# Pre-layernorm ReLU graph attention layer with residual add, over 32 batches

A Trainium2 kernel in raw Bass, and a series of changes to it. Each change is traced through the code, then its result is given.

The kernel walks 32 batches in slots from -1 to 31. Slots 2 to 29 sit in a Fori of two slots per trip, and slot s finishes batch s while it prepares batches s + 1 and s + 2. The sync engine loads x into three rotating parts of x_sb, spreads the q row and the attention a and b rows through DRAM into rows, and stores the results. The vector engine, gpsimd and the scalar engine normalize x into fp16 high and low halves. The tensor engine multiplies these by adj.T and the q and k vectors into psY, and later multiplies y by the attention tiles into psO. The scalar and vector engines build each attention tile in att_steps as a maximum of two scaled exponential rows, and they finish with relu and the residual add. All order between engines comes from counted semaphores, most with a fixed number of increments per batch.

## The reference

~~~python
import numpy as np
import jax
import jax.numpy as jnp
def _softmax(x, axis=-1):
    return jax.nn.softmax(x, axis=axis)
def _gelu(x):
    return jax.nn.gelu(x, approximate=True)
def _silu(x):
    return jax.nn.silu(x)
def _sigmoid(x):
    return jax.nn.sigmoid(x)
def _layernorm(x, axis=-1, eps=1e-5):
    m = jnp.mean(x, axis=axis, keepdims=True)
    v = jnp.var(x, axis=axis, keepdims=True)
    return (x - m) / jnp.sqrt(v + eps)
def _scatter_add(tgt, idx, src, axis=0):
    return tgt.at[idx].add(src)
def _segment_sum(src, seg, n):
    return jax.ops.segment_sum(src, seg, n)
kernel_name = 'mk_adj_preln_d1_adj_1024_567e30'
def setup_inputs(seed: int = 0):
    np.random.seed(seed)
    _w = jnp.asarray
    def _rec_inputs():
        import jax
        import jax.numpy as jnp
        _gk = jax.random.key(seed)
        x = -0.0003929 + 0.9999 * jax.random.normal(jax.random.fold_in(_gk, 1), (32, 512, 1024), jnp.float32)
        _a = jax.random.bernoulli(jax.random.fold_in(_gk, 2), 0.0625, (512, 512))
        _a = jnp.logical_or(_a, jnp.swapaxes(_a, -1, -2))
        _a = jnp.logical_or(_a, jnp.eye(512, dtype=bool))
        _af = _a.astype(jnp.float32)
        _af = _af * jax.random.uniform(jax.random.fold_in(_gk, 3), (512, 512), jnp.float32, 0.05, 0.198159)
        adj = _af
        return x, adj
    x, adj = _rec_inputs()
    def _L0_gnn_setup():
        import jax, jax.numpy as jnp
        import numpy as np
        NEG_SLOPE = 0.01
        key = jax.random.key(seed)
        k1, k2, k3, k4, k5 = jax.random.split(key, 5)
        B, C, N, O = (32, 512, 1024, 512)
        x = jax.random.normal(k1, (B, C, N), dtype=jnp.float32)
        wq = jax.random.normal(k2, (C,), dtype=jnp.float32) * (1.0 / np.sqrt(C))
        wk = jax.random.normal(k3, (C,), dtype=jnp.float32) * (1.0 / np.sqrt(C))
        wm = jax.random.normal(k4, (O, C), dtype=jnp.float32) * (1.0 / np.sqrt(C))
        bm = jax.random.normal(k5, (O,), dtype=jnp.float32) * 0.01
        return {'x': x, 'wq': wq, 'wk': wk, 'wm': wm, 'bm': bm}
    _L0_gnn_all = _L0_gnn_setup()
    _L0_gnn_in = {k: v for k, v in _L0_gnn_all.items() if k in ('wq', 'wk', 'bm', )}
    del _L0_gnn_all
    return {
        "x": x,
        "adj": adj,
        "L0_gnn_wq": _L0_gnn_in["wq"],
        "L0_gnn_wk": _L0_gnn_in["wk"],
        "L0_gnn_bm": _L0_gnn_in["bm"],
    }
def reference(x, adj, L0_gnn_wq, L0_gnn_wk, L0_gnn_bm):
    import jax
    import jax.numpy as jnp
    def _L0_gnn_ref(x, wq, wk, wm, bm):
        import jax, jax.numpy as jnp
        import numpy as np
        NEG_SLOPE = 0.01
        q = jnp.einsum('c,bcn->bn', wq, x)
        k = jnp.einsum('c,bcn->bn', wk, x)
        scores = q[:, None, :] + k[:, :, None]
        scores = jnp.where(scores > 0, scores, NEG_SLOPE * scores)
        att = jax.nn.softmax(scores, axis=-1)
        agg = jnp.einsum('bcn,bmn->bcm', x, att)
        out = jnp.einsum('oc,bcm->bom', wm, agg) + bm[None, :, None]
        return jax.nn.relu(out)
    h = jnp.maximum(_layernorm(x, axis=-1), 0.0)
    x = x + _L0_gnn_ref(h, L0_gnn_wq, L0_gnn_wk, adj, L0_gnn_bm)
    return x
_drawn_inputs = setup_inputs
def setup_inputs(seed=0):
    import zlib
    import numpy as np
    out = dict(_drawn_inputs(seed))
    spreads = {}
    factors = {'L0_gnn_wq': 8.0, 'L0_gnn_wk': 8.0, 'L0_gnn_bm': 8.0}
    for name, (base, spread) in spreads.items():
        noise = np.random.default_rng([zlib.crc32(name.encode()), seed]).standard_normal(out[name].shape)
        drawn = base * np.exp(spread * noise) if base else spread * noise
        out[name] = jnp.asarray(drawn.astype(out[name].dtype))
    for name, factor in factors.items():
        out[name] = (out[name] * factor).astype(out[name].dtype)
    return out
~~~

## The kernel

This version passes the check below.

~~~python
import concourse.bass as bass
from concourse import mybir
from contextlib import ExitStack
def preln_graph_attention_kernel(
    nc: bass.Bass,
    x: bass.AP,
    adj: bass.AP,
    wq: bass.AP,
    wk: bass.AP,
    bm: bass.AP,
    out: bass.AP,
):
    f32, f16, bf16, u32 = mybir.dt.float32, mybir.dt.float16, mybir.dt.bfloat16, mybir.dt.uint32
    ALU = mybir.AluOpType
    ACT = mybir.ActivationFunctionType
    AX = mybir.AxisListType
    NB, C, N = x.shape
    O = adj.shape[0]
    P = 128
    CT, OT, NT = C // P, O // P, N // P
    MH = 512
    HALVES = N // MH
    GROUPS = HALVES * OT
    XS = 3
    OB = 4
    WC = O + 2
    WB = WC // 2
    EPS = 1e-5
    SLOPE = 0.01
    ATT_SCALE = 2.0 ** 15
    Z_CAP = 80.0
    MIN_SCALE = 2.0 ** -120
    EXPONENT_BITS = 0x7F800000
    q_dram = nc.dram_tensor("q_row", [N], f32).ap()
    ab_dram = nc.dram_tensor("ab_rows", [2, N], f32).ap()
    ctx = ExitStack()
    with ctx:
        def sb(name, shape, dt):
            return ctx.enter_context(nc.sbuf_tensor(name, shape, dt))
        def sem(name):
            return ctx.enter_context(nc.semaphore(name))
        x_sb = sb("x_sb", [P, XS, CT, N], f32)
        h_sb = sb("h_sb", [P, 2, CT, N], f16)
        y_sb = sb("y_sb", [P, 2, 2, NT, WC], f16)
        att_sb = sb("att_sb", [P, 2, 2, NT, N], f16)
        w_sb = sb("w_sb", [P, 2, CT, WC], f16)
        rows = sb("rows", [P, 2, N], f32)
        xn = sb("xn", [P, 2, N], f32)
        att_a = sb("att_a", [P, 2, N], f32)
        att_f = sb("att_f", [P, 2, N], f32)
        unused = sb("unused", [P, 2, N], bf16)
        stats = sb("stats", [P, CT, 2, 6], f32)
        mean_var = sb("mean_var", [P, CT, 2], f32)
        var_eps = sb("var_eps", [P, CT], f32)
        minus_half = sb("minus_half", [P, CT], f32)
        minus_one = sb("minus_one", [P, CT], f32)
        three_halves = sb("three_halves", [P, CT], f32)
        eps = sb("eps", [P, CT], f32)
        rs0 = sb("rs0", [P, CT], f32)
        rs1 = sb("rs1", [P, CT], f32)
        rs2 = sb("rs2", [P, CT], f32)
        rs3 = sb("rs3", [P, CT], f32)
        rstd = sb("rstd", [P, CT], f32)
        shift = sb("shift", [P, CT], f32)
        qk_col = sb("qk_col", [P, 2, 2, NT], f32)
        qmax = sb("qmax", [P, 3], f32)
        z_col = sb("z_col", [P, 2, NT], f32)
        r_col = sb("r_col", [P, NT], f32)
        e_col = sb("e_col", [P, 2, NT], f32)
        den = sb("den", [P, NT], f32)
        rden = sb("rden", [P, NT], f32)
        ab_col = sb("ab_col", [P, 2, NT], f32)
        bias = sb("bias", [P, OT], f32)
        out_scale = sb("out_scale", [P, OT], f32)
        qk_scale = sb("qk_scale", [P, 2], f32)
        prep = att_sb[:, 0, :, :, :].rearrange("p a t m -> p (a t m)").bitcast(f32)
        adj_f = prep[:, 0:OT * C].rearrange("p (o c) -> p o c", o=OT)
        adj_s = prep[:, OT * C:2 * OT * C].rearrange("p (o c) -> p o c", o=OT)
        qk_all = prep[:, 2 * OT * C:2 * OT * C + 2 * C].rearrange("p (j c) -> p j c", j=2)
        at = 2 * OT * C + 2 * C
        ident = prep[:, at:at + P]
        qk_w = prep[:, at + P:at + P + 2 * CT].rearrange("p (j c) -> p j c", j=2)
        qk_ws = prep[:, at + P + 8:at + P + 8 + 2 * CT].rearrange("p (j c) -> p j c", j=2)
        amax = prep[:, at + P + 16:at + P + 22]
        amax_g = prep[:, at + P + 24:at + P + 30]
        pow2 = prep[:, at + P + 32:at + P + 38]
        inv2 = prep[:, at + P + 40:at + P + 46]
        h_one = att_sb[:, 1, :, 0:CT, :]
        psY = ctx.enter_context(nc.psum_tensor("psY", [P, 2, 2, 512], f32))
        psO = ctx.enter_context(nc.psum_tensor("psO", [P, OB, MH], f32))
        x_loaded = [[sem(f"x_loaded{o}_{p}") for p in range(2)] for o in range(CT)]
        x_stored = [sem(f"x_stored{o}") for o in range(OT)]
        s_adj = [sem(f"adj_loaded{o}") for o in range(OT)]
        s_w = sem("vectors_loaded")
        s_prep = sem("prep_step")
        s_ident = sem("ident_ready")
        s_const = sem("const_ready")
        s_wT = sem("adj_transposed")
        s_whi = sem("w_hi_ready")
        s_w_ready = sem("w_ready")
        s_stats = sem("stats_ready")
        s_mv = sem("mean_var_ready")
        s_rs = sem("rstd_step")
        s_rstd = sem("rstd_ready")
        s_xn = sem("xn_ready")
        s_hhi = sem("h_hi_ready")
        s_h = sem("h_ready")
        s_ydone = sem("y_done")
        s_yhi = sem("y_hi_ready")
        s_y = sem("y_ready")
        s_qk = sem("qk_ready")
        s_qout = sem("q_in_dram")
        s_qbc = sem("q_spread")
        s_qmax = sem("qmax_step")
        s_z = sem("z_step")
        s_e = sem("e_ready")
        s_den = sem("den_ready")
        s_rden = sem("rden_ready")
        s_ab = sem("ab_ready")
        s_about = sem("ab_in_dram")
        s_abbc = sem("ab_spread")
        s_a = sem("att_a_ready")
        s_af = sem("att_f_ready")
        s_ahi = sem("att_hi_ready")
        s_att = sem("att_ready")
        s_odone = sem("out_done")
        s_relu = sem("relu_ready")
        s_added = sem("residual_added")
        block = ctx.enter_context(nc.Block())
        def slots(eng, slot):
            for s in (-1, 0, 1):
                slot(s, s % 2)
            with eng.Fori(0, (NB - 4) // 2) as i:
                for par in range(2):
                    slot(eng.snap(2 * i + (2 + par)), par)
            for s in (NB - 2, NB - 1):
                slot(s, s % 2)
        def ahead(s):
            return NB - 1 - s if isinstance(s, int) else 2
        def is_slot(s, *which):
            return isinstance(s, int) and s in which
        def tiles_before(b):
            return 0 if is_slot(b, 0, 1) else NT // 2
        def x_tile(b, o, lo=0, hi=N):
            if isinstance(b, int):
                return x_sb[:, b % XS, o, lo:hi]
            return x_sb[:, bass.ds(b, 1), o, lo:hi]
        def x_slot(eng, b):
            return b if isinstance(b, int) else eng.snap(b % XS)
        def h_of(b):
            return h_one if is_slot(b, 1) else h_sb
        def flat(b, ap):
            return ap if isinstance(b, int) else ap.rearrange("p (a n) -> p a n", a=1)
        @block.sync
        def _(sp):
            for o in range(OT):
                sp.dma_start(adj_f[:, o, :], adj[o * P:(o + 1) * P, :]).then_inc(s_adj[o], 16)
            def load_x(b, par, stored):
                xs = x_slot(sp, b)
                for o in range(CT):
                    if not is_slot(b, 0, 1, 2):
                        sp.wait_ge(x_stored[o], stored)
                    src = x[b, o * P:(o + 1) * P, :] if isinstance(b, int) else \
                        x[bass.ds(b, 1), o * P:(o + 1) * P, :].rearrange("b p n -> p b n")
                    sp.dma_start(x_tile(xs, o), src).then_inc(x_loaded[o][par], 16)
            load_x(0, 0, 0)
            load_x(1, 1, 0)
            def slot(s, par):
                xs = None if is_slot(s, -1) else x_slot(sp, s)
                if ahead(s) >= 2 and not is_slot(s, -1):
                    load_x(s + 2, par, s * 16)
                if ahead(s) >= 1:
                    sp.wait_ge(s_qk, s + 2)
                    sp.dma_start(q_dram.rearrange("(p t) -> p t", t=NT), qk_col[:, 1 - par, 0, :]).then_inc(s_qout, 16)
                    if not is_slot(s, -1):
                        sp.wait_ge(s_att, (s + 1) * NT)
                        sp.nop(nofuse=True)
                    sp.wait_ge(s_qout, (s + 2) * 16)
                    sp.dma_start(rows[:, 0, :], q_dram.rearrange("(a n) -> a n", a=1).broadcast_to([P, N]))\
                      .then_inc(s_qbc, 16)
                    sp.wait_ge(s_ab, s + 2)
                    sp.dma_start(ab_dram.rearrange("j (p t) -> p j t", t=NT), ab_col[:, :, :]).then_inc(s_about, 16)
                    sp.wait_ge(s_about, (s + 2) * 16)
                    sp.dma_start(rows[:, :, :],
                                 ab_dram.rearrange("(a j) n -> a j n", a=1).broadcast_to([P, 2, N]))\
                      .then_inc(s_abbc, 16)
                if not is_slot(s, -1):
                    for o in range(OT):
                        sp.wait_ge(s_added, s * GROUPS + (CT + GROUPS - OT + o + 1))
                        dst = out[s, o * P:(o + 1) * P, :] if isinstance(s, int) else \
                            out[bass.ds(s, 1), o * P:(o + 1) * P, :].rearrange("b p n -> p b n")
                        sp.dma_start(dst, x_tile(xs, o)).then_inc(x_stored[o], 16)
            slots(sp, slot)
            for o in range(OT):
                sp.wait_ge(x_stored[o], 16 * NB)
        @block.gpsimd
        def _(pool):
            nc.gpsimd.memset(ident, 0.0).then_inc(s_ident, 1)
            nc.gpsimd.memset(minus_half[:, :], -0.5)
            nc.gpsimd.memset(minus_one[:, :], -1.0)
            nc.gpsimd.memset(three_halves[:, :], 1.5)
            nc.gpsimd.memset(eps[:, :], EPS).then_inc(s_const, 1)
            pool.wait_ge(s_ident, 1)
            nc.gpsimd.affine_select(out=ident, in_=ident, compare_op=ALU.not_equal, fill=1.0, base=0,
                                    pattern=[[-1, P]], channel_multiplier=1).then_inc(s_ident, 1)
            pool.wait_ge(s_const, 1)
            def inverse_root(b):
                STEPS = 8
                pool.wait_ge(s_mv, b + 1)
                nc.gpsimd.tensor_tensor(var_eps[:, :], mean_var[:, :, 1], eps[:, :], ALU.add).then_inc(s_rs, 1)
                pool.wait_ge(s_rs, b * STEPS + 1)
                nc.gpsimd.tensor_tensor(rs0[:, :], var_eps[:, :], minus_half[:, :], ALU.pow).then_inc(s_rs, 1)
                pool.wait_ge(s_rs, b * STEPS + 2)
                nc.gpsimd.tensor_tensor(rs1[:, :], var_eps[:, :], rs0[:, :], ALU.mult).then_inc(s_rs, 1)
                pool.wait_ge(s_rs, b * STEPS + 3)
                nc.gpsimd.tensor_tensor(rs2[:, :], rs1[:, :], rs0[:, :], ALU.mult).then_inc(s_rs, 1)
                pool.wait_ge(s_rs, b * STEPS + 4)
                nc.gpsimd.tensor_tensor(rs3[:, :], rs2[:, :], minus_half[:, :], ALU.mult).then_inc(s_rs, 1)
                pool.wait_ge(s_rs, b * STEPS + 5)
                nc.gpsimd.tensor_tensor(rs1[:, :], rs3[:, :], three_halves[:, :], ALU.add).then_inc(s_rs, 1)
                pool.wait_ge(s_rs, b * STEPS + 6)
                nc.gpsimd.tensor_tensor(rstd[:, :], rs1[:, :], rs0[:, :], ALU.mult).then_inc(s_rs, 1)
                pool.wait_ge(s_rs, b * STEPS + 7)
                nc.gpsimd.tensor_tensor(rs3[:, :], mean_var[:, :, 0], rstd[:, :], ALU.mult).then_inc(s_rs, 1)
                pool.wait_ge(s_rs, b * STEPS + 8)
                nc.gpsimd.tensor_tensor(shift[:, :], rs3[:, :], minus_one[:, :], ALU.mult).then_inc(s_rstd, 1)
            inverse_root(0)
            def slot(s, par):
                if ahead(s) >= 2:
                    inverse_root(s + 2)
            slots(pool, slot)
        @block.scalar
        def _(act):
            for j, w in enumerate((wq, wk)):
                act.dma_start(qk_all[:, j, :], w.rearrange("(a c) -> a c", a=1).broadcast_to([P, C])).then_inc(s_w, 16)
            for j, w in enumerate((wq, wk)):
                act.dma_start(qk_w[:, j, :], w.rearrange("(t p) -> p t", p=P), allow_slow_non_contiguous=True)\
                   .then_inc(s_w, 16)
            act.dma_start(bias[:, :], bm.rearrange("(t p) -> p t", p=P), allow_slow_non_contiguous=True)\
               .then_inc(s_w, 16)
            for c in range(CT):
                act.wait_ge(s_wT, CT)
                nc.scalar.activation(w_sb[:, 0, c, 0:O], psO[:, c, :], ACT.Copy).then_inc(s_whi, 1)
            def h_hi(b, o, xs):
                if o == 0:
                    act.wait_ge(s_rstd, b + 1)
                if not is_slot(b, 0, 1):
                    act.wait_ge(s_h, b * CT + (o - 1))
                    nc.scalar.activation(flat(b, xn[:, o % 2, :]), x_tile(xs, o), ACT.Identity,
                                         bias=shift[:, o:o + 1], scale=rstd[:, o:o + 1]).then_inc(s_xn, 1)
                nc.scalar.activation(flat(b, h_of(b)[:, 0, o, :]), x_tile(xs, o), ACT.Relu,
                                     bias=shift[:, o:o + 1], scale=rstd[:, o:o + 1]).then_inc(s_hhi, 1)
            def exps(b, par):
                q = qk_col[:, par, 0, :]
                act.wait_ge(s_z, b * 2 + 2)
                nc.scalar.activation(rows[:, 1, :], rows[:, 0, :], ACT.Exp, bias=qmax[:, 2:3], scale=SLOPE)
                nc.scalar.activation(r_col[:, :], z_col[:, 1, :], ACT.Exp)
                nc.scalar.activation(rows[:, 0, :], rows[:, 0, :], ACT.Exp, bias=qmax[:, 1:2]).then_inc(s_e, 1)
                nc.scalar.activation(e_col[:, 0, :], q, ACT.Exp, bias=qmax[:, 1:2])
                nc.scalar.activation(e_col[:, 1, :], q, ACT.Exp, bias=qmax[:, 2:3], scale=SLOPE).then_inc(s_e, 1)
            def att_a_part(b, par, t):
                if t == 0:
                    act.wait_ge(s_e, b * 2 + 2)
                    act.wait_ge(s_abbc, b * 16 + 16)
                if not (is_slot(b, 0) and t < 2):
                    act.wait_ge(s_af, b * NT + (t - 1))
                nc.scalar.activation(att_a[:, t % 2, :], rows[:, 0, :], ACT.Copy,
                                     scale=e_col[:, 0, t:t + 1]).then_inc(s_a, 1)
            def att_hi(b, par, t):
                act.wait_ge(s_af, b * NT + (t + 1))
                nc.scalar.activation(att_sb[:, par, 0, t, :], att_f[:, t % 2, :], ACT.Copy).then_inc(s_ahi, 1)
            def att_steps(b, par, lo, hi):
                for t in range(lo, hi, 2):
                    for step in (att_a_part, att_hi):
                        for u in (t, t + 1):
                            step(b, par, u)
                            yield
            def y_hi(b, par, t):
                act.wait_ge(s_ydone, b * NT + (t + 1))
                nc.scalar.activation(y_sb[:, par, 0, t, :].rearrange("p (j c) -> p j c", j=2),
                                     psY[:, t % 2, :, 0:WB], ACT.Copy).then_inc(s_yhi, 1)
            def relu(s, g):
                act.wait_ge(s_odone, s * GROUPS + (g + 1))
                nc.scalar.activation(psO[:, g % OB, :], psO[:, g % OB, :], ACT.Relu,
                                     bias=bias[:, g % OT:g % OT + 1],
                                     scale=out_scale[:, g % OT:g % OT + 1]).then_inc(s_relu, 1)
            for o in range(CT):
                h_hi(0, o, 0)
            def slot(s, par):
                if is_slot(s, -1):
                    for t in range(NT):
                        y_hi(0, 0, t)
                        if t >= 4:
                            h_hi(1, t - 4, 1)
                    return
                steps = att_steps(s, par, tiles_before(s), NT)
                for t in range(NT if ahead(s) >= 1 else 0):
                    if is_slot(s, 0) and t == 2:
                        exps(0, 0)
                    if not is_slot(s, 0):
                        next(steps, None)
                        if tiles_before(s) == 0:
                            next(steps, None)
                    y_hi(s + 1, 1 - par, t)
                for _ in steps:
                    pass
                xs = x_slot(act, s + 2) if ahead(s) >= 2 else None
                relu(s, 0)
                if is_slot(s, 0):
                    for g in (1, 2, 3):
                        relu(s, g)
                    for o in range(CT):
                        h_hi(2, o, xs)
                    relu(s, 4)
                    exps(1, 1)
                else:
                    if ahead(s) >= 1:
                        exps(s + 1, 1 - par)
                    relu(s, 1)
                    if ahead(s) >= 2:
                        h_hi(s + 2, 0, xs)
                        h_hi(s + 2, 1, xs)
                    relu(s, 2)
                    if ahead(s) >= 2:
                        h_hi(s + 2, 2, xs)
                        h_hi(s + 2, 3, xs)
                    relu(s, 3)
                    relu(s, 4)
                if ahead(s) >= 1:
                    steps = att_steps(s + 1, 1 - par, 0, tiles_before(s + 1))
                    for _ in range(4):
                        next(steps, None)
                    relu(s, 5)
                    for _ in steps:
                        pass
                else:
                    relu(s, 5)
                relu(s, 6)
                relu(s, 7)
            slots(act, slot)
        @block.vector
        def _(dve):
            def layer_stats(b, par, o, xs):
                dve.wait_ge(x_loaded[o][par], b * 8 + (16 - 8 * par))
                for j in range(2):
                    step = nc.vector.bn_stats(stats[:, o, j, :], x_tile(xs, o, j * 512, (j + 1) * 512))
                if o < CT - 1:
                    return
                step.then_inc(s_stats, 1)
                dve.wait_ge(s_stats, b + 1)
                dve.nop(nofuse=True)
                for o in range(CT):
                    step = nc.vector.bn_aggr(mean_var[:, o, :], stats[:, o, :, :].rearrange("p a b -> p (a b)"))
                step.then_inc(s_mv, 1)
            def layer_norm(b, o):
                if o == 0:
                    dve.wait_ge(s_rstd, b + 1)
                if not (b == 0 and o < 2):
                    dve.wait_ge(s_h, b * CT + (o - 1))
                nc.vector.tensor_scalar(xn[:, o % 2, :], x_tile(b, o), mean_var[:, o, 0:1], rstd[:, o:o + 1],
                                        ALU.subtract, ALU.mult).then_inc(s_xn, 1)
            def h_lo(b, o):
                dve.wait_ge(s_xn, b * CT + (o + 1))
                dve.wait_ge(s_hhi, b * CT + (o + 1))
                nc.vector.scalar_tensor_tensor(h_of(b)[:, 1, o, :], xn[:, o % 2, :], 0.0,
                                               h_of(b)[:, 0, o, :], ALU.max, ALU.subtract).then_inc(s_h, 1)
            for o in range(OT):
                dve.wait_ge(s_adj[o], 16)
                nc.vector.reduce_max(amax[:, o:o + 1], adj_f[:, o, :], AX.X, apply_absolute_value=True)
            dve.wait_ge(s_w, 16 * 5)
            for j in range(2):
                step = nc.vector.reduce_max(amax[:, OT + j:OT + j + 1], qk_all[:, j, :], AX.X,
                                            apply_absolute_value=True)
            step.then_inc(s_prep, 1)
            dve.wait_ge(s_prep, 1)
            nc.vector.tensor_scalar(amax_g, amax, MIN_SCALE, None, ALU.max).then_inc(s_prep, 1)
            dve.wait_ge(s_prep, 2)
            nc.vector.tensor_scalar(pow2.bitcast(u32), amax_g.bitcast(u32), EXPONENT_BITS, None,
                                    ALU.bitwise_and).then_inc(s_prep, 1)
            dve.wait_ge(s_prep, 3)
            nc.vector.reciprocal(inv2, pow2).then_inc(s_prep, 1)
            nc.vector.tensor_scalar(out_scale[:, :], pow2[:, 0:OT], 1.0 / ATT_SCALE, None, ALU.mult)
            nc.vector.tensor_copy(qk_scale[:, :], pow2[:, OT:OT + 2])
            dve.wait_ge(s_prep, 4)
            for o in range(OT):
                nc.vector.tensor_scalar(adj_s[:, o, :], adj_f[:, o, :], inv2[:, o:o + 1], None, ALU.mult)
            for j in range(2):
                step = nc.vector.tensor_scalar(qk_ws[:, j, :], qk_w[:, j, :], inv2[:, OT + j:OT + j + 1], None,
                                               ALU.mult)
            step.then_inc(s_prep, 1)
            dve.wait_ge(s_prep, 5)
            w_vec = [w_sb[:, i, :, O:WC].rearrange("p c j -> p j c") for i in range(2)]
            nc.vector.tensor_copy(w_vec[0], qk_ws).then_inc(s_prep, 1)
            layer_stats(0, 0, 0, 0)
            dve.wait_ge(s_prep, 6)
            nc.vector.tensor_tensor(w_vec[1], qk_ws, w_vec[0], ALU.subtract)
            for o in range(1, CT):
                layer_stats(0, 0, o, 0)
            for c in range(CT):
                dve.wait_ge(s_whi, c + 1)
                nc.vector.tensor_tensor(w_sb[:, 1, c, 0:O], psO[:, c, :], w_sb[:, 0, c, 0:O], ALU.subtract)\
                  .then_inc(s_added, 1)
            for o in (0, 2):
                for step in (layer_norm, h_lo):
                    step(0, o)
                    step(0, o + 1)
            def y_lo(b, par, t):
                dve.wait_ge(s_yhi, b * NT + (t + 1))
                step = nc.vector.tensor_tensor(qk_col[:, par, :, t], psY[:, t % 2, 1, WB - 2:WB], qk_scale[:, :],
                                               ALU.mult)
                if t == NT - 1:
                    step.then_inc(s_qk, 1)
                nc.vector.tensor_tensor(y_sb[:, par, 1, t, :].rearrange("p (j c) -> p j c", j=2),
                                        psY[:, t % 2, :, 0:WB],
                                        y_sb[:, par, 0, t, :].rearrange("p (j c) -> p j c", j=2),
                                        ALU.subtract).then_inc(s_y, 1)
            def q_max(b, par):
                dve.wait_ge(s_qbc, b * 16 + 16)
                nc.vector.reduce_max(qmax[:, 0:1], rows[:, 0, :], AX.X).then_inc(s_qmax, 1)
                dve.wait_ge(s_qmax, b + 1)
                nc.vector.tensor_scalar(z_col[:, 0, :], qk_col[:, par, 1, :], qmax[:, 0:1], 1.0 - SLOPE,
                                        ALU.add, ALU.mult).then_inc(s_z, 1)
                nc.vector.tensor_scalar(qmax[:, 1:2], qmax[:, 0:1], -1.0, None, ALU.mult)
                nc.vector.tensor_scalar(qmax[:, 2:3], qmax[:, 0:1], -SLOPE, None, ALU.mult)
                dve.wait_ge(s_z, b * 2 + 1)
                nc.vector.tensor_scalar(z_col[:, 1, :], z_col[:, 0, :], Z_CAP, None, ALU.min).then_inc(s_z, 1)
            def denominator(b, t):
                if t == 0:
                    dve.wait_ge(s_e, b * 2 + 1)
                if not (is_slot(b, 0) and t < 2):
                    dve.wait_ge(s_den, b * NT + (t - 1))
                nc.vector.scalar_tensor_tensor(unused[:, t % 2, :], rows[:, 0, :], r_col[:, t:t + 1],
                                               rows[:, 1, :], ALU.mult, ALU.max,
                                               accum_out=den[:, t:t + 1]).then_inc(s_den, 1)
            def a_and_b(b):
                dve.wait_ge(s_den, b * NT + NT)
                nc.vector.reciprocal(rden[:, :], den[:, :]).then_inc(s_rden, 1)
                dve.wait_ge(s_rden, b + 1)
                nc.vector.tensor_scalar(ab_col[:, 1, :], rden[:, :], ATT_SCALE, None, ALU.mult)
                nc.vector.scalar_tensor_tensor(ab_col[:, 0, :], rden[:, :], ATT_SCALE, r_col[:, :],
                                               ALU.mult, ALU.mult).then_inc(s_ab, 1)
            def att_sum(b, par, t):
                if t == 0:
                    dve.wait_ge(s_e, b * 2 + 2)
                dve.wait_ge(s_a, b * NT + (t + 1))
                if not (is_slot(b, 0) and t < 2):
                    dve.wait_ge(s_att, b * NT + (t - 1))
                nc.vector.scalar_tensor_tensor(att_f[:, t % 2, :], rows[:, 1, :], e_col[:, 1, t:t + 1],
                                               att_a[:, t % 2, :], ALU.mult, ALU.max).then_inc(s_af, 1)
            def att_lo(b, par, t):
                dve.wait_ge(s_ahi, b * NT + (t + 1))
                nc.vector.tensor_tensor(att_sb[:, par, 1, t, :], att_f[:, t % 2, :],
                                        att_sb[:, par, 0, t, :], ALU.subtract).then_inc(s_att, 1)
            def att_steps(b, par, lo, hi):
                for t in range(lo, hi, 2):
                    for step in (att_sum, att_lo):
                        for u in (t, t + 1):
                            step(b, par, u)
                            yield
            def add(s, g, xs):
                half, o = divmod(g, OT)
                dve.wait_ge(s_relu, s * GROUPS + (g + 1))
                xt = x_tile(xs, o, half * MH, (half + 1) * MH)
                nc.vector.tensor_tensor(xt, flat(s, psO[:, g % OB, :]), xt, ALU.add).then_inc(s_added, 1)
            def slot(s, par):
                if is_slot(s, -1):
                    for t in range(NT):
                        y_lo(0, 0, t)
                        if t < CT:
                            layer_stats(1, 1, t, 1)
                        elif t < CT + 2:
                            o = (t - CT) * 2
                            for step in (layer_norm, h_lo):
                                step(1, o)
                                step(1, o + 1)
                    return
                steps = att_steps(s, par, tiles_before(s), NT)
                for t in range(NT if ahead(s) >= 1 else 0):
                    if is_slot(s, 0):
                        if t == 1:
                            q_max(0, 0)
                        if 3 <= t < 7:
                            denominator(0, 2 * (t - 3))
                            denominator(0, 2 * (t - 3) + 1)
                        if t == 7:
                            a_and_b(0)
                    else:
                        next(steps, None)
                        if tiles_before(s) == 0:
                            next(steps, None)
                    y_lo(s + 1, 1 - par, t)
                for _ in steps:
                    pass
                xs = x_slot(dve, s)
                if ahead(s) >= 2:
                    xs2 = x_slot(dve, s + 2)
                    for o in range(CT):
                        layer_stats(s + 2, par, o, xs2)
                if is_slot(s, 0):
                    for g in range(4):
                        add(s, g, xs)
                    for o in range(CT):
                        h_lo(2, o)
                    q_max(1, 1)
                    add(s, 4, xs)
                    for t in range(NT):
                        denominator(1, t)
                    a_and_b(1)
                    for g in range(5, GROUPS):
                        add(s, g, xs)
                    return
                if ahead(s) >= 1:
                    q_max(s + 1, 1 - par)
                add(s, 0, xs)
                if ahead(s) >= 1:
                    for t in range(NT // 2):
                        denominator(s + 1, t)
                add(s, 1, xs)
                if ahead(s) >= 1:
                    for t in range(NT // 2, NT):
                        denominator(s + 1, t)
                    a_and_b(s + 1)
                add(s, 2, xs)
                if ahead(s) >= 2:
                    h_lo(s + 2, 0)
                    h_lo(s + 2, 1)
                add(s, 3, xs)
                if ahead(s) >= 2:
                    h_lo(s + 2, 2)
                    h_lo(s + 2, 3)
                if ahead(s) >= 1:
                    steps = att_steps(s + 1, 1 - par, 0, tiles_before(s + 1))
                    for g in (4, 5):
                        for _ in range(4):
                            next(steps, None)
                        add(s, g, xs)
                else:
                    add(s, 4, xs)
                    add(s, 5, xs)
                add(s, 6, xs)
                add(s, 7, xs)
            slots(dve, slot)
        @block.tensor
        def _(pe):
            pe.wait_ge(s_ident, 2)
            pe.wait_ge(s_prep, 5)
            for c in range(CT):
                for o in range(OT):
                    step = nc.tensor.transpose(psO[:, c, o * P:(o + 1) * P], adj_s[:, o, c * P:(c + 1) * P], ident)
                step.then_inc(s_wT, 1)
            pe.wait_ge(s_added, CT)
            def y_gemm(b, par):
                for t in range(NT):
                    if not (is_slot(b, 0) and t < 2):
                        pe.wait_ge(s_y, b * NT + (t - 1))
                    for c in range(CT):
                        if t == 0:
                            pe.wait_ge(s_h, b * CT + (c + 1))
                        for n, (hp, wp) in enumerate(((0, 0), (0, 1), (1, 0))):
                            for j in range(2):
                                step = nc.tensor.matmul(psY[:, t % 2, j, 0:WB], h_of(b)[:, hp, c, t:N:NT],
                                                        w_sb[:, wp, c, j * WB:(j + 1) * WB],
                                                        start=(c == 0 and n == 0), stop=(c == CT - 1 and n == 2))
                    step.then_inc(s_ydone, 1)
            def out_part(s, par, g, t):
                half, o = divmod(g, OT)
                if t == 0:
                    pe.wait_ge(s_added, s * GROUPS + (g + 1))
                if g == 0:
                    pe.wait_ge(s_y, s * NT + (t + 1))
                    pe.wait_ge(s_att, s * NT + (t + 1))
                for n, (yp, ap) in enumerate(((0, 0), (0, 1), (1, 0))):
                    step = nc.tensor.matmul(psO[:, g % OB, :], y_sb[:, par, yp, t, o * P:(o + 1) * P],
                                            att_sb[:, par, ap, t, half * MH:(half + 1) * MH],
                                            start=(t == 0 and n == 0), stop=(t == NT - 1 and n == 2))
                if t == NT - 1:
                    step.then_inc(s_odone, 1)
            def out_gemm(s, par):
                if tiles_before(s) == 0:
                    for t in range(NT):
                        for g in range(OT):
                            out_part(s, par, g, t)
                for g in range(OT if tiles_before(s) == 0 else 0, GROUPS):
                    for t in range(NT):
                        out_part(s, par, g, t)
            def slot(s, par):
                if ahead(s) >= 1:
                    y_gemm(s + 1, 1 - par)
                if not is_slot(s, -1):
                    out_gemm(s, par)
            slots(pe, slot)
_INS = ['x', 'adj', 'L0_gnn_wq', 'L0_gnn_wk', 'L0_gnn_bm']
def kernel(**inputs):
    import numpy as _np
    import concourse.bacc as _bacc
    from concourse import mybir as _mybir
    from concourse.bass_utils import run_bass_kernel_spmd as _run
    nc = _bacc.Bacc("TRN2", target_bir_lowering=False, num_devices=1)
    arrays, args = {}, []
    for name in _INS:
        a = _np.ascontiguousarray(inputs[name])
        arrays[f"in_{name}_dram"] = a
        args.append(nc.dram_tensor(f"in_{name}_dram", a.shape, _mybir.dt.from_np(a.dtype), kind="ExternalInput").ap())
    shape = _np.shape(inputs['x'])
    args.append(nc.dram_tensor("out_0_dram", shape, _mybir.dt.float32, kind="ExternalOutput").ap())
    preln_graph_attention_kernel(nc, *args)
    r = _run(nc, [arrays], core_ids=[0])
    return r.results[0]["out_0_dram"]
~~~

## The check

Each version is built for the chip and then run in the instruction-level simulator with its race detector on. The run must end, and the outputs must be finite and agree with the reference within bounds. A version can fail by a data race (a PSUM bank conflict among them), a semaphore race, a deadlock, NaN or inf, wrong values, a read of memory that it has not written, or a refusal by the build. The simulator fills memory that was never written with NaN and refuses most reads of bytes that still belong to an earlier tile.

## Change 1, to the kernel above

~~~diff
--- before.py
+++ after.py
@@ -167,15 +167,15 @@
             load_x(1, 1, 0)
             def slot(s, par):
                 xs = None if is_slot(s, -1) else x_slot(sp, s)
+                att_made = (s + 1) * NT if isinstance(s, int) else sp.snap((s + 1) * NT)
                 if ahead(s) >= 2 and not is_slot(s, -1):
                     load_x(s + 2, par, s * 16)
                 if ahead(s) >= 1:
                     sp.wait_ge(s_qk, s + 2)
                     sp.dma_start(q_dram.rearrange("(p t) -> p t", t=NT), qk_col[:, 1 - par, 0, :]).then_inc(s_qout, 16)
+                    sp.wait_ge(s_qout, (s + 2) * 16)
                     if not is_slot(s, -1):
-                        sp.wait_ge(s_att, (s + 1) * NT)
-                        sp.nop(nofuse=True)
-                    sp.wait_ge(s_qout, (s + 2) * 16)
+                        sp.wait_ge(s_att, att_made)
                     sp.dma_start(rows[:, 0, :], q_dram.rearrange("(a n) -> a n", a=1).broadcast_to([P, N]))\
                       .then_inc(s_qbc, 16)
                     sp.wait_ge(s_ab, s + 2)
~~~

The change has the sync engine wait on s_qout before s_att, takes the s_att target from att_made, computed at the start of the slot, and drops the nop between the waits. Two things are to be checked: whether the load into rows[:, 0, :] starts only after both s_qout and s_att reach their targets, and whether att_made holds (s + 1) * NT at its wait in every Fori slot.

In slot s, from 0 to 30, the sync engine issues the q store with `.then_inc(s_qout, 16)`, waits `sp.wait_ge(s_qout, (s + 2) * 16)`, waits `sp.wait_ge(s_att, att_made)`, then issues the load into `rows[:, 0, :]`. s_qout gains 16 per slot, so (s + 2) * 16 counts this slot's own store; s_att gains one per att_lo, 8 per batch. The Trainium skill, "DMA: Bandwidth & Descriptors", puts a DMA's waits on the issuing sequencer before dispatch. Both counters only rise, so either order demands both. s_qout needs only the store just issued, so taking it first withholds nothing from the engines that raise s_att, and the nop carried no wait or increment.

In slots 0, 1 and 30 s is an int, and att_made is 8, 16 and 248. In the Fori body `sp.snap((s + 1) * NT)` stands once per par and is evaluated on every trip, from 24 at s = 2 to 240 at s = 29. load_x follows with its own snap of `b % XS`. A snapped value is held apart from later register work, so each wait meets its own slot's target.

Verdict: it passes the check.

Result: the version passed the check.

## Change 2, to the kernel above

This one passes the check and is taken as given; a later change starts from it.

~~~diff
--- before.py
+++ after.py
@@ -158,7 +158,7 @@
             def load_x(b, par, stored):
                 xs = x_slot(sp, b)
                 for o in range(CT):
-                    if not is_slot(b, 0, 1, 2):
+                    if not is_slot(b, *range(XS)):
                         sp.wait_ge(x_stored[o], stored)
                     src = x[b, o * P:(o + 1) * P, :] if isinstance(b, int) else \
                         x[bass.ds(b, 1), o * P:(o + 1) * P, :].rearrange("b p n -> p b n")
~~~

## Change 3, on top of change 2

~~~diff
--- before.py
+++ after.py
@@ -140,7 +140,11 @@
         def is_slot(s, *which):
             return isinstance(s, int) and s in which
         def tiles_before(b):
-            return 0 if is_slot(b, 0, 1) else NT // 2
+            return 0 if is_slot(b, 0, 1) else NT if is_slot(b, NB - 1) else NT // 2
+        def steps_before_y(s, t):
+            if tiles_before(s) > 0:
+                return 1
+            return 0 if is_slot(s, 0) or t < 2 else 3
         def x_tile(b, o, lo=0, hi=N):
             if isinstance(b, int):
                 return x_sb[:, b % XS, o, lo:hi]
@@ -165,9 +169,10 @@
                     sp.dma_start(x_tile(xs, o), src).then_inc(x_loaded[o][par], 16)
             load_x(0, 0, 0)
             load_x(1, 1, 0)
+            load_x(2, 0, 0)
             def slot(s, par):
                 xs = None if is_slot(s, -1) else x_slot(sp, s)
-                if ahead(s) >= 2 and not is_slot(s, -1):
+                if ahead(s) >= 2 and not is_slot(s, -1, 0):
                     load_x(s + 2, par, s * 16)
                 if ahead(s) >= 1:
                     sp.wait_ge(s_qk, s + 2)
@@ -290,17 +295,15 @@
                 if is_slot(s, -1):
                     for t in range(NT):
                         y_hi(0, 0, t)
-                        if t >= 4:
-                            h_hi(1, t - 4, 1)
+                        if 2 <= t < 2 + CT:
+                            h_hi(1, t - 2, 1)
                     return
                 steps = att_steps(s, par, tiles_before(s), NT)
                 for t in range(NT if ahead(s) >= 1 else 0):
                     if is_slot(s, 0) and t == 2:
                         exps(0, 0)
-                    if not is_slot(s, 0):
+                    for _ in range(steps_before_y(s, t)):
                         next(steps, None)
-                        if tiles_before(s) == 0:
-                            next(steps, None)
                     y_hi(s + 1, 1 - par, t)
                 for _ in steps:
                     pass
@@ -466,13 +469,13 @@
                 if is_slot(s, -1):
                     for t in range(NT):
                         y_lo(0, 0, t)
-                        if t < CT:
-                            layer_stats(1, 1, t, 1)
-                        elif t < CT + 2:
-                            o = (t - CT) * 2
-                            for step in (layer_norm, h_lo):
-                                step(1, o)
-                                step(1, o + 1)
+                        if t < 2:
+                            layer_stats(1, 1, 2 * t, 1)
+                            layer_stats(1, 1, 2 * t + 1, 1)
+                        elif t < 6:
+                            step = (layer_norm, h_lo)[t % 2]
+                            for o in range(2):
+                                step(1, (t - 2) // 2 * 2 + o)
                     return
                 steps = att_steps(s, par, tiles_before(s), NT)
                 for t in range(NT if ahead(s) >= 1 else 0):
@@ -484,15 +487,16 @@
                             denominator(0, 2 * (t - 3) + 1)
                         if t == 7:
                             a_and_b(0)
-                    else:
+                    for _ in range(steps_before_y(s, t)):
                         next(steps, None)
-                        if tiles_before(s) == 0:
-                            next(steps, None)
                     y_lo(s + 1, 1 - par, t)
+                if is_slot(s, 0):
+                    for o in range(CT):
+                        layer_stats(2, 0, o, 2)
                 for _ in steps:
                     pass
                 xs = x_slot(dve, s)
-                if ahead(s) >= 2:
+                if ahead(s) >= 2 and not is_slot(s, 0):
                     xs2 = x_slot(dve, s + 2)
                     for o in range(CT):
                         layer_stats(s + 2, par, o, xs2)
@@ -534,6 +538,8 @@
                         for _ in range(4):
                             next(steps, None)
                         add(s, g, xs)
+                    for _ in steps:
+                        pass
                 else:
                     add(s, 4, xs)
                     add(s, 5, xs)
~~~

The change issues load_x(2, 0, 0) before the slots, moves batch 1 and 2 normalization earlier, and repaces att_steps through steps_before_y and tiles_before. Two things are to be checked: whether x_loaded[o][0] at 16 means that batch 0's tile has landed in x_sb, and whether the scalar and vector engines walk att_steps in matching orders, so that waits on s_a, s_af and s_ahi can all be met.

On the sync engine `load_x(0, 0, 0)`, `load_x(1, 1, 0)` and `load_x(2, 0, 0)` now follow one another, and load_x takes no x_stored wait for b in range(XS). Batches 0 and 2 both have par 0, so tile o of each adds 16 to the same `x_loaded[o][0]`. The vector engine's layer_stats(0, 0, 0, 0) waits for that count to be 0 * 8 + 16 = 16, then bn_stats reads batch 0's tile.

No line holds batch 2's load behind that wait. The Trainium skill, "DMA: Bandwidth & Descriptors", says that a 128-partition tile runs on 16 engines, each posting +1, and that two DMAs in flight on one semaphore can fill the count early. Eight engines done with both loads give 16 while the other eight still owe batch 0's partitions, so 16 does not mean that batch 0 landed.

Both engines take their att_steps counts from the same steps_before_y and tiles_before: att_sum follows the equal-numbered att_a_part, and att_lo the equal-numbered att_hi. Those waits can be met; the shared x_loaded count is what breaks, and bn_stats can read unloaded bytes.

Verdict: it fails with a semaphore race.

Result: the version failed with a semaphore race.

~~~text
SemaphoreRace: DVE (I-1287) waits for semaphore $100 x_loaded0_0 >= 16, which can be met by SP (I-56) (incremented it to 16) and also by SP (I-64) (incremented it to 32): on hardware the wait may pass after either.
~~~

## Change 4, to the kernel above

~~~diff
--- before.py
+++ after.py
@@ -260,7 +260,6 @@
                 nc.scalar.activation(e_col[:, 1, :], q, ACT.Exp, bias=qmax[:, 2:3], scale=SLOPE).then_inc(s_e, 1)
             def att_a_part(b, par, t):
                 if t == 0:
-                    act.wait_ge(s_e, b * 2 + 2)
                     act.wait_ge(s_abbc, b * 16 + 16)
                 if not (is_slot(b, 0) and t < 2):
                     act.wait_ge(s_af, b * NT + (t - 1))
~~~

The change removes the scalar engine's wait on s_e from att_a_part, leaving the s_abbc wait at the first tile. Two things are to be checked: whether s_abbc reaching b * 16 + 16 implies the second s_e increment of exps for that batch, and whether e_col[:, 0, :] is completely written before att_a_part reads it as its scale.

exps issues five activations. The third, into `rows[:, 0, :]`, carries the first s_e increment; `e_col[:, 0, :]` comes fourth with none; `e_col[:, 1, :]` comes fifth with the second. s_abbc follows the load of the a and b rows, which follows s_about and s_ab. s_ab follows the denominators, and of s_e those wait only for `b * 2 + 1`, the first increment. So by this path s_abbc at b * 16 + 16 covers three of the five activations.

For batch 1, exps(1, 1) runs in slot 0 and is followed by relu(0, 5), relu(0, 6) and relu(0, 7). Those wait on output groups whose s_added waits end at add(0, 1) to add(0, 3), all fed by relus issued before exps. Slot 1 then opens with att_a_part(1, 1, 0), which waits for s_abbc at 32 and s_af at 7; the latter counts batch 0's att_sum.

For batch 1 no wait covers the fourth activation, so reading `e_col[:, 0, t:t + 1]` as scale is unordered with its write. Sharing the scalar queue is no substitute: the Trainium skill, "VectorE: DVE Perf Modes", denies that a same-engine read after write is safe without a semaphore.

Verdict: it fails with a data race.

Result: the version failed with a data race.

~~~text
RaceCondition: Single-core race (core 0)
READ(e_col) without proper synchronization with prior op WRITE(e_col) which is Activation instruction #71, but this READ is only synchronized with Activation instructions through #70.
Prior Instruction I-709 : ACT Activation out=[dt.float32@e_col_set:[[16, 128], [1, 8]]] in=[dt.float32@qk_col_set+16:[[32, 128], [1, 8]], dt.float32@qmax_set+1:[[3, 128], [1, 1]], 1, 0] func=ActivationFunctionType.Exp 
Current Instruction I-719 : ACT Activation wait:S[att_f_ready]>=7 out=[dt.float32@att_a_set:[[2048, 128], [1, 1024]]] in=[dt.float32@rows_set:[[2048, 128], [1, 1024]], 0, dt.float32@e_col_set:[[16, 128], [1, 1]], 0] func=ActivationFunctionType.Copy  update:S[att_a_ready]++1
~~~

## Change 5, to the kernel above

~~~diff
--- before.py
+++ after.py
@@ -466,13 +466,13 @@
                 if is_slot(s, -1):
                     for t in range(NT):
                         y_lo(0, 0, t)
-                        if t < CT:
-                            layer_stats(1, 1, t, 1)
-                        elif t < CT + 2:
-                            o = (t - CT) * 2
-                            for step in (layer_norm, h_lo):
-                                step(1, o)
-                                step(1, o + 1)
+                        if t < 2:
+                            layer_stats(1, 1, 2 * t, 1)
+                            layer_stats(1, 1, 2 * t + 1, 1)
+                        elif t < 6:
+                            step = (layer_norm, h_lo)[t % 2]
+                            for o in range(2):
+                                step(1, (t - 2) // 2 * 2 + o)
                     return
                 steps = att_steps(s, par, tiles_before(s), NT)
                 for t in range(NT if ahead(s) >= 1 else 0):
~~~

The change makes the vector engine run layer_stats for batch 1 in the first two steps of slot -1 and spread layer_norm and h_lo over the next four. Two things are to be checked: whether the s_hhi waits of h_lo can be met with h_hi(1, t - 4, 1) placed after y_hi, and whether batch 0's reads of mean_var, rstd and shift finish before batch 1 overwrites them.

In slot -1 the vector engine runs y_lo(0, 0, t) before its extra work at t. At t = 3 h_lo(1, 0) and h_lo(1, 1) need s_hhi at 5 and 6, which the scalar engine raises after y_hi for tiles 4 and 5. Those need the tensor engine's tiles 4 and 5, which wait for s_y at 3 and 4; y_lo through t = 3 has made it 4. At t = 5 h_lo(1, 2) and h_lo(1, 3) need y_hi for tiles 6 and 7, hence s_y at 5 and 6, and six y_lo are issued. h_hi(1, 0, 1) also needs s_rstd at 2, which starts from layer_stats at t = 1. Every s_hhi wait can be met.

Batch 1's bn_aggr overwrites mean_var at t = 1. Before the slots, layer_norm(0, 0) waited for s_rstd at 1, the end of inverse_root(0). h_lo(0, 3) waited for s_xn at 4 and s_hhi at 4, so the vector reads of mean_var and the scalar reads of rstd and shift were over. gpsimd rewrites rstd and shift only after s_mv reaches 2, which that bn_aggr raises. All batch 0 reads come first.

Verdict: it passes the check.

Result: the version passed the check.

## Change 6, on top of change 5

~~~diff
--- before.py
+++ after.py
@@ -140,7 +140,11 @@
         def is_slot(s, *which):
             return isinstance(s, int) and s in which
         def tiles_before(b):
-            return 0 if is_slot(b, 0, 1) else NT // 2
+            return 0 if is_slot(b, 0, 1) else NT if is_slot(b, NB - 1) else NT // 2
+        def steps_before_y(s, t):
+            if tiles_before(s) > 0:
+                return 1
+            return 0 if is_slot(s, 0) or t < 2 else 3
         def x_tile(b, o, lo=0, hi=N):
             if isinstance(b, int):
                 return x_sb[:, b % XS, o, lo:hi]
@@ -158,16 +162,18 @@
             def load_x(b, par, stored):
                 xs = x_slot(sp, b)
                 for o in range(CT):
-                    if not is_slot(b, 0, 1, 2):
+                    if not is_slot(b, *range(XS)):
                         sp.wait_ge(x_stored[o], stored)
                     src = x[b, o * P:(o + 1) * P, :] if isinstance(b, int) else \
                         x[bass.ds(b, 1), o * P:(o + 1) * P, :].rearrange("b p n -> p b n")
                     sp.dma_start(x_tile(xs, o), src).then_inc(x_loaded[o][par], 16)
             load_x(0, 0, 0)
             load_x(1, 1, 0)
+            sp.wait_ge(s_mv, 1)
+            load_x(2, 0, 0)
             def slot(s, par):
                 xs = None if is_slot(s, -1) else x_slot(sp, s)
-                if ahead(s) >= 2 and not is_slot(s, -1):
+                if ahead(s) >= 2 and not is_slot(s, -1, 0):
                     load_x(s + 2, par, s * 16)
                 if ahead(s) >= 1:
                     sp.wait_ge(s_qk, s + 2)
@@ -290,17 +296,15 @@
                 if is_slot(s, -1):
                     for t in range(NT):
                         y_hi(0, 0, t)
-                        if t >= 4:
-                            h_hi(1, t - 4, 1)
+                        if 2 <= t < 2 + CT:
+                            h_hi(1, t - 2, 1)
                     return
                 steps = att_steps(s, par, tiles_before(s), NT)
                 for t in range(NT if ahead(s) >= 1 else 0):
                     if is_slot(s, 0) and t == 2:
                         exps(0, 0)
-                    if not is_slot(s, 0):
+                    for _ in range(steps_before_y(s, t)):
                         next(steps, None)
-                        if tiles_before(s) == 0:
-                            next(steps, None)
                     y_hi(s + 1, 1 - par, t)
                 for _ in steps:
                     pass
@@ -484,15 +488,16 @@
                             denominator(0, 2 * (t - 3) + 1)
                         if t == 7:
                             a_and_b(0)
-                    else:
+                    for _ in range(steps_before_y(s, t)):
                         next(steps, None)
-                        if tiles_before(s) == 0:
-                            next(steps, None)
                     y_lo(s + 1, 1 - par, t)
+                if is_slot(s, 0):
+                    for o in range(CT):
+                        layer_stats(2, 0, o, 2)
                 for _ in steps:
                     pass
                 xs = x_slot(dve, s)
-                if ahead(s) >= 2:
+                if ahead(s) >= 2 and not is_slot(s, 0):
                     xs2 = x_slot(dve, s + 2)
                     for o in range(CT):
                         layer_stats(s + 2, par, o, xs2)
@@ -534,6 +539,8 @@
                         for _ in range(4):
                             next(steps, None)
                         add(s, g, xs)
+                    for _ in steps:
+                        pass
                 else:
                     add(s, 4, xs)
                     add(s, 5, xs)
~~~

The change issues load_x(2, 0, 0) before the slots, behind a wait on s_mv, moves h_hi(1) and layer_stats(2) earlier, and repaces att_steps. Two things are to be checked: whether s_mv at 1 means that every batch 0 wait on x_loaded[o][0] has passed, and whether scalar and vector att_steps, under steps_before_y and tiles_before, can meet each other's waits on s_a, s_af and s_ahi.

s_mv is raised by the last bn_aggr of layer_stats, which is reached only when o is CT - 1. For batch 0 the vector program has layer_stats(0, 0, o, 0) for o = 0 to 3, each waiting for `x_loaded[o][0]` at 16, and bn_aggr follows the fourth. s_mv at 1 therefore lies beyond all four waits. The sync engine issues `load_x(2, 0, 0)` only then, moving each count from 16 to 32, the target of layer_stats(2, 0, o, 2). The vector path to s_mv uses only loads that their engines issue before any wait.

In slots 2 to 30 both engines take one of 8 steps before each y tile. In slot 1 both take none for t < 2, then 3 per tile until the 16 are spent. In slot 0 both drain 16 after the tiles. att_sum waits on the equal-numbered att_a_part, att_lo on the equal-numbered att_hi, att_hi on att_sum two steps back, att_a_part on att_sum four back. For batch 31 scalar takes 4 and 12 around relu(30, 5), and vector 4, 4 and 8; that relu needs add(30, 1), already issued. Every wait points backward.

Verdict: it passes the check.

Result: the version passed the check.

## Change 7, on top of change 6

~~~diff
--- before.py
+++ after.py
@@ -169,11 +169,9 @@
                     sp.dma_start(x_tile(xs, o), src).then_inc(x_loaded[o][par], 16)
             load_x(0, 0, 0)
             load_x(1, 1, 0)
-            sp.wait_ge(s_mv, 1)
-            load_x(2, 0, 0)
             def slot(s, par):
                 xs = None if is_slot(s, -1) else x_slot(sp, s)
-                if ahead(s) >= 2 and not is_slot(s, -1, 0):
+                if ahead(s) >= 2 and not is_slot(s, -1):
                     load_x(s + 2, par, s * 16)
                 if ahead(s) >= 1:
                     sp.wait_ge(s_qk, s + 2)
~~~

The change removes the early load_x(2, 0, 0) with its s_mv wait and issues that load from slot 0 of the sync engine. Two things are to be checked: whether the sync engine reaches that load without needing anything the vector engine produces after layer_stats(2, 0, o, 2), and whether x_loaded[o][0] receives batch 2's increments only after batch 0's waits on it have passed.

In slot -1 the sync engine waits for s_qk at 1, s_qout at 16, s_ab at 1 and s_about at 16; slot 0 then opens with load_x(2, 0, 0), which has no x_stored wait since 2 is in range(XS). s_qk comes from y_lo(0, 0, 7) in the vector engine's slot -1. s_ab comes from a_and_b(0) at t == 7 of its slot 0, issued before layer_stats(2, 0, o, 2). a_and_b(0) needs the denominators, they need exps(0, 0), that needs q_max(0, 0), and that needs s_qbc from a load issued before the s_ab wait. The load depends on nothing after layer_stats(2, 0, o, 2), so the vector wait for 2 * 8 + 16 = 32 can be met.

Batch 0's waits for `x_loaded[o][0]` at 16 are the four in layer_stats(0, 0, o, 0), ahead of every vector slot. The sync engine issues batch 2's tiles after s_ab reaches 1, an increment much later in that same vector program. Each count stands at 16 with its wait passed before it moves to 32. Batch 2 lands in `x_sb[:, 2]`, which no earlier batch used.

Verdict: it passes the check.

Result: the version passed the check.
